# A change to a kernel

A Trainium2 kernel in raw Bass. Each change is traced through the code before it is run; then its result is given, and at the end why.

## The inputs

From the reference program:

~~~python
kernel_name = 'mk_gnn_preln_d2_gnn_r32_e87aa8'
~~~

The reference program's inputs, by name, type and shape:

~~~text
x: float32 [3125, 96]
src: int32 [53125]
dst: int32 [53125]
edge_attr_32: float32 [53125, 32]
L0_gnn_W: float32 [96, 96]
L0_gnn_B: float32 [96, 96]
L1_gnn_We: float32 [32, 96]
L1_gnn_be: float32 [96]
L1_gnn_W1: float32 [96, 96]
L1_gnn_b1: float32 [96]
L1_gnn_W2: float32 [96, 96]
L1_gnn_b2: float32 [96]
L1_gnn_gamma: float32 [96]
L1_gnn_beta: float32 [96]
~~~

## The kernel

This version passes the check below. Parts that the changes do not touch are left out, as marked.

~~~python
import concourse.bass as bass
from concourse import mybir
from contextlib import ExitStack
N_NODES = 3125
FEAT = 96
EDGE_FEAT = 32
N_EDGES = 53125
TILE = 128
TILES_PER_GROUP = 8
GROUP = TILE * TILES_PER_GROUP
N_GROUPS = -(-N_EDGES // GROUP)
N_TILES = N_GROUPS * TILES_PER_GROUP
PADDED_EDGES = N_TILES * TILE
LAST_TILE = (N_EDGES - 1) // TILE
LAST_ROWS = N_EDGES - LAST_TILE * TILE
SLOTS = 4
ROUNDS = N_GROUPS // SLOTS
WINDOW = 80
N_WINDOWS = -(-N_NODES // WINDOW)
DENSE_K = SLOTS - 1
SRC_BUFFERS = 4
# ... lines 22 to 27 stand in the diff
ROW = FEAT + 1
BANK = 512
CHUNK_BOUNDS = (0, 5, 10, 15, 20, 22, BLOCKS)
CHUNK_COMPLETE = (3, 6, 9, 12, 12, ROUNDS)
CHUNKS = [range(b0, b1) for b0, b1 in zip(CHUNK_BOUNDS, CHUNK_BOUNDS[1:])]
N_CHUNKS = len(CHUNKS)
STARTS = [0] + sorted(set(CHUNK_COMPLETE[:-1]))
SPANS = [(r0, r1, [c for c in range(N_CHUNKS) if CHUNK_COMPLETE[c] == r0])
         for r0, r1 in zip(STARTS, STARTS[1:] + [ROUNDS])]
SELF_TERMS = ((0,), (1,), (2,), (3, 4), (5,))
SELF_SECOND = [chunks[1] for chunks in SELF_TERMS if len(chunks) > 1]
DVE_BLOCKS = 1
# ... lines 40 to 46 stand in the diff
    return slice(CHUNKS[c].start * PARTS, CHUNKS[c].stop * PARTS)
def half_blocks(c, half):
    blocks = CHUNKS[c]
# ... lines 50 to 56 stand in the diff
    bf16 = mybir.dt.bfloat16
    ALU = mybir.AluOpType
    ACT = mybir.ActivationFunctionType
    AX = mybir.AxisListType.X
    tables = [nc.dram_tensor(f"feature_table{layer}", (N_NODES, FEAT), fp32, kind="Internal").ap()
              for layer in range(2)]
    def node_major(array):
        return array.rearrange("(b p) f -> p b f", p=PARTS)
    with ExitStack() as ctx:
        def sb(name, shape, dt=fp32):
            return ctx.enter_context(nc.sbuf_tensor(name, shape, dt))
# ... lines 68 to 73 stand in the diff
        mean_var = sb("mean_var", [PARTS, BLOCKS, 2])
        rstd = sb("rstd", [PARTS, BLOCKS])
        neg_mean_rstd = sb("neg_mean_rstd", [PARTS, BLOCKS])
        degree = sb("degree", [PARTS, BLOCKS])
        hT = sb("hT", [FEAT, N_NODES])
        r1T = sb("r1T", [FEAT, N_NODES])
        h2T_space = sb("h2T_space", [TILE, N_NODES])
        h2T = h2T_space[0:FEAT]
        h_rest = h2T_space[0:PARTS, 0:BLOCKS * FEAT].rearrange("p (b f) -> p b f", f=FEAT)
# ... lines 83 to 90 left out
        grp_min = sb("grp_min", [N_GROUPS, 1])
        grp_max = sb("grp_max", [N_GROUPS, 1])
        grp_early = sb("grp_early", [N_GROUPS, 1])
        grp_odd = sb("grp_odd", [N_GROUPS, 1])
        grp_diag = sb("grp_diag", [N_GROUPS, N_GROUPS])
# ... lines 96 to 112 stand in the diff
        h_parts = [sb(f"h_part{i}", [PARTS, BLOCKS, ROW], bf16) for i in range(3)]
        gate_in = sb("gate_in", [1, 1], i32)
        gate_out = sb("gate_out", [1, 1], i32)
        w_neigh_sb = sb("w_neigh_sb", [ROW, ROW])
        w_self_sb = sb("w_self_sb", [FEAT, FEAT])
        w_edge_sb = sb("w_edge_sb", [EDGE_FEAT + 1, FEAT])
        w1_sb = sb("w1_sb", [FEAT, FEAT])
        w2_sb = sb("w2_sb", [FEAT, FEAT])
# ... lines 121 to 125 left out
        eps_col = sb("eps_col", [TILE, 1])
        first_root = sb("first_root", [1, 1])
        psum = ctx.enter_context(nc.psum_tensor("psum", [TILE, 8, BANK], fp32))
        window_ps = [psum[:, 0, first:first + WINDOW] for first in (0, 2 * TILE, 3 * TILE)]
# ... lines 130 to 136 stand in the diff
        def half_columns(c, half):
            blocks = half_blocks(c, half)
            return slice(blocks.start * PARTS, blocks.stop * PARTS)
        def half_ps(bank, c, half):
            return psum[0:FEAT, bank, 0:len(half_blocks(c, half)) * PARTS]
        counts_ps = psum[0:WINDOW, 1:8, :].rearrange("d b n -> d (b n)")
        T_BLOCKS = 2 * BANK // WINDOW
        countsT_chunks = [(b, min(b + T_BLOCKS, BLOCKS)) for b in range(0, BLOCKS, T_BLOCKS)]
        def countsT_ps(n):
            b0, b1_ = countsT_chunks[n]
            bank = psum[0:PARTS, 1 + n, :].bitcast(fp16)
            return bank[:, 0:(b1_ - b0) * WINDOW].rearrange("s (b d) -> s b d", d=WINDOW)
# ... lines 149 to 156 stand in the diff
            if layer == 1:
                return half_ps((3, 5, 6, 7)[(2 * c + half) % 4], c, half)
            if c in SELF_SECOND:
                first = half * len(half_blocks(c, 0)) * PARTS
                return psum[0:FEAT, 5, first:first + len(half_blocks(c, half)) * PARTS]
            return half_ps(5 + half, c, half)
        x_loaded = [sem(f"x_loaded{c}") for c in range(N_CHUNKS)]
        src_loaded = sem("src_loaded")
# ... lines 165 to 171 stand in the diff
        consts_made = sem("consts_made")
        dve_step = sem("dve_step")
        gate_passed = sem("gate_passed")
        slot_ready = sem("slot_ready")
# ... lines 176 to 178 left out
        h_dve = sem("h_dve")
        h_act = sem("h_act")
# ... lines 181 to 190 left out
        scattered = [sem(f"scattered{layer}") for layer in range(2)]
# ... lines 192 to 205 left out
        pass_scattered = sem("pass_scattered")
# ... lines 207 to 210 left out
        edge_terms = sem("edge_terms")
        summed = sem("summed")
        message_ready = sem("message_ready")
# ... lines 214 to 217 left out
        h2_ready = sem("h2_ready")
# ... lines 219 to 225 left out
        b1_col, b2_col, gamma_col, beta_col = (vectors[:, i:i + 1] for i in range(4))
# ... lines 227 to 229 left out
        def _(sp):
            for c in range(N_CHUNKS):
                for p0, p1 in PART_SPANS:
                    sp.dma_start(x_sb[p0:p1, chunk_blocks(c)],
                                 node_major(x)[p0:p1, chunk_blocks(c)]).then_inc(x_loaded[c], 16)
            sp.dma_start(src_numbers[:], source_numbers.to_broadcast([TILE, SRC_PITCH])
                         ).then_inc(numbers_loaded, 16)
            for layer in range(2):
                for c in range(N_CHUNKS):
                    sp.wait_ge(h_dve, layer * N_CHUNKS + c + 1)
                    sp.wait_ge(h_act, layer * N_CHUNKS + c + 1)
                    for p0, p1 in PART_SPANS:
# ... lines 242 to 254 stand in the diff
                for p0, p1 in PART_SPANS:
                    sp.dma_start(node_major(out)[p0:p1, chunk_blocks(c)],
                                 x_mid[p0:p1, chunk_blocks(c)]).then_inc(out_written, 16)
            for written in (*table_written, out_written):
                sp.wait_ge(written, 32 * N_CHUNKS)
        @block.gpsimd
        def _(pool):
            nc.gpsimd.memset(gate_in[:], 0).then_inc(gate_passed, 1)
            pool.wait_ge(gate_passed, 1)
            nc.gpsimd.memset(edges[EDGE_FEAT:, :, :], 1.0).then_inc(sums_cleared, 1)
# ... lines 265 to 277 stand in the diff
                    ).then_inc(gathered[layer][k], 16)
            pool.wait_ge(table_written[0], 32 * N_CHUNKS)
            for k in range(DENSE_K):
                gather_group(0, 0, k)
            pool.wait_ge(routing_ready, 1)
            odd = pool.value_load(odd_i[0:1, 0:1], min_val=0, max_val=2 * N_GROUPS)
            with pool.If(odd):
                gather_group(0, 0, DENSE_K)
                with pool.Fori(1, ROUNDS) as r:
                    for k in range(SLOTS):
                        gather_group(0, r, k)
            with pool.Else():
                with pool.Fori(1, ROUNDS) as r:
# ... lines 291 to 299 stand in the diff
            def chained(instruction):
                steps[0] += 1
                instruction.then_inc(dve_step, 1)
                dve.wait_ge(dve_step, steps[0])
            def statistics(features, c):
                blocks = CHUNKS[c]
                for b in blocks:
                    last = nc.vector.bn_stats(block_stats[:, b], features[:, b])
                chained(last)
                for b in blocks:
                    last = nc.vector.bn_aggr(mean_var[:, b], block_stats[:, b])
                last.then_inc(var_ready, 1)
            def normalise(features, c, layer):
                here = chunk_blocks(c)
# ... lines 314 to 318 left out
                for b in own:
                    last = nc.vector.tensor_scalar(h[:, b], features[:, b], mean_var[:, b, 0:1], 0.0,
                                                   ALU.subtract, ALU.max)
                chained(last)
                for b in own:
                    last = nc.vector.tensor_scalar(h[:, b], h[:, b], rstd[:, b:b + 1], None, ALU.mult)
                last.then_inc(h_dve, 1)
# ... lines 326 to 343 left out
            nc.vector.tensor_copy(slot_idx[:].rearrange("p s t -> p (s t)"),
                                  src_idx[:, 0:SLOTS * TILES_PER_GROUP]).then_inc(slot_ready, SLOTS)
# ... lines 346 to 352 left out
            nc.vector.tensor_tensor(grp_odd[:], grp_odd[:], grp_early[:], ALU.add).then_inc(diag_ready, 1)
# ... lines 354 to 367 left out
            def make_onehot(dst_of_edge, made):
                shape = [TILE, TILES_PER_GROUP, WINDOW]
# ... lines 370 to 372 left out
            def source_onehot(tile, n):
                return nc.vector.tensor_scalar(src_onehot[:, n % SRC_BUFFERS], src_numbers[:], src_f[:, tile], None,
                                               ALU.is_equal).then_inc(src_onehot_ready, 1)
# ... lines 376 to 378 left out
            for j in range(SRC_BUFFERS):
                tile = DENSE_K * TILES_PER_GROUP + j
                source_onehot(slice(tile, tile + 1), j)
            def add_self_terms(chunks):
                for c in chunks:
# ... lines 384 to 397 stand in the diff
            def dense_onehots(r, tiles):
                group = r * SLOTS + DENSE_K
                if 0 in tiles:
                    make_onehot(dst_rel[:, bass.ds(group * TILES_PER_GROUP, TILES_PER_GROUP)],
                                dst_onehot).then_inc(dst_onehot_ready, 1)
                for j in tiles:
                    dve.wait_ge(src_onehot_free, r * TILES_PER_GROUP + j + 1)
                    source_onehot(bass.ds(group * TILES_PER_GROUP + j, 1), j)
            def split_features(i):
                dve.wait_ge(part_made, i + 1)
                nc.vector.tensor_tensor(h_rest[:], (h, h_rest)[i][:], h_parts[i][:, :, 0:FEAT],
                                        ALU.subtract).then_inc(rest_made, 1)
            def dense_round(r, span=None):
                begins = span is not None
                first, last = begins and r == 0, begins and r == ROUNDS - 1
# ... lines 413 to 427 left out
                group_onehot(0, r, 2)
                chunks = SPANS[span][2] if begins else []
                for c in chunks[:1]:
                    finish_chunk(0, c, general=False)
# ... lines 432 to 442 stand in the diff
                    dense_onehots(r + 1, range(SRC_BUFFERS))
            def refill_slot(group, k):
                nc.vector.tensor_copy(
                    slot_idx[:, k, :],
                    src_idx[:, bass.ds((group + SLOTS) * TILES_PER_GROUP, TILES_PER_GROUP)]
                ).then_inc(slot_ready, 1)
            def group_onehot(layer, r, k):
                group_tiles = bass.ds((r * SLOTS + k) * TILES_PER_GROUP, TILES_PER_GROUP)
# ... lines 451 to 457 stand in the diff
                    start = group_start(group)
# ... lines 459 to 467 stand in the diff
                        dve.wait_ge(window_added, r * SLOTS + (3 if k == 2 else k))
                    added = add_window(layer, start, window_ps[place(layer, k)])
                    if layer == 0:
                        added.then_inc(window_added, 1)
                else:
                    with dve.Fori(0, N_WINDOWS) as w:
                        passes = (layer * N_GROUPS + group) * N_WINDOWS + w
                        nc.vector.tensor_tensor(
                            dst_pass[:], dst_f[:, group_tiles],
                            windows_f[:, bass.ds(w, 1)].to_broadcast([TILE, TILES_PER_GROUP]),
                            ALU.subtract).then_inc(pass_shifted, 1)
                        dve.wait_ge(pass_shifted, passes + 1)
                        make_onehot(dst_pass[:], onehot[0]).then_inc(pass_onehot, 1)
                        dve.wait_ge(pass_scattered, passes + 1)
                        add_window(layer, w * WINDOW, window_ps[0])
                if layer == 0 or general:
                    refill_slot(group, k)
            def finish_chunk(layer, c, general):
                if layer == 1:
                    chained(nc.vector.drain())
                if layer == 0:
                    here = chunk_blocks(c)
# ... lines 490 to 493 left out
                    for i, b in enumerate(CHUNKS[c]):
                        last = nc.vector.scalar_tensor_tensor(
# ... lines 496 to 506 left out
                else:
                    dve.wait_ge(hT_copied, 4 * N_CHUNKS)
                    here = chunk_nodes(c)
                    nc.vector.tensor_tensor(hT[:, here], hT[:, here], sums[1][0:FEAT, here],
                                            ALU.add).then_inc(hT_summed, 1)
# ... lines 512 to 518 stand in the diff
            dve.wait_ge(sums_cleared, 3)
            def complete_sums():
                chained(nc.vector.drain())
                nc.vector.drain().then_inc(sums_done, 1)
            def run_layer(layer, general):
# ... lines 524 to 534 left out
                elif layer == 0:
                    for span, (r0, r1, chunks) in enumerate(SPANS):
                        dense_round(r0, span)
                        if r0 + 1 < r1:
                            with dve.Fori(r0 + 1, r1) as r:
                                dense_round(r)
# ... lines 541 to 553 stand in the diff
                with dve.If(odd):
                    run_layer(layer, general=True)
                after = steps[0]
                steps[0] = before
# ... lines 558 to 560 left out
            dve.wait_ge(h2_ready, 2 * N_CHUNKS)
# ... lines 562 to 566 left out
            nc.vector.tensor_tensor(bn_shift[:], beta_col, bn_shift[:], ALU.subtract).then_inc(bn_ready, 1)
            for c in range(N_CHUNKS):
                dve.wait_ge(result_done, c + 1)
                nc.vector.tensor_tensor(x_mid[:, chunk_blocks(c)], x_mid[:, chunk_blocks(c)],
                                        node_ps(RESULT_BANK + c, c, FEAT), ALU.add).then_inc(out_ready, 1)
        @block.scalar
        def _(act):
            act.dma_start(grp_i[:], dst_grouped).then_inc(grp_loaded, 16)
            act.dma_start(constants_sb[:], constants).then_inc(constants_loaded, 16)
            act.dma_start(src_idx[:, 0:N_TILES], src).then_inc(src_loaded, 16)
            act.dma_start(src_idx[:, N_TILES:], src[:, 0:SLOTS * TILES_PER_GROUP]).then_inc(src_loaded, 16)
            act.dma_start(dst_i[:], dst).then_inc(dst_loaded, 16)
            def deviations(layer, c):
                act.wait_ge(var_ready, layer * N_CHUNKS + c + 1)
                nc.scalar.activation(rstd[:, chunk_blocks(c)], mean_var[:, chunk_blocks(c), 1], ACT.Sqrt,
                                     bias=eps_col[0:PARTS]).then_inc(std_ready, 1)
            def normalise(features, layer, c):
                act.wait_ge(std_inv, layer * N_CHUNKS + c + 1)
                for b in CHUNKS[c][DVE_BLOCKS:]:
                    last = nc.scalar.activation(h[:, b], features[:, b], ACT.Relu, bias=neg_mean_rstd[:, b:b + 1],
                                                scale=rstd[:, b:b + 1])
                last.then_inc(h_act, 1)
            def copy_transposed(layer, chunks):
                for c in chunks:
                    for half in range(2):
                        halves = 2 if layer == 0 and c in SELF_SECOND else half + 1
                        act.wait_ge(transposed, 2 * (layer * N_CHUNKS + c) + halves)
                        nc.scalar.copy(hT[:, half_columns(c, half)],
                                       transposed_ps(layer, c, half)).then_inc(hT_copied, 1)
# ... lines 596 to 607 left out
            nc.scalar.copy(identity_h[:], identity[0:WINDOW, 0:WINDOW]).then_inc(identity_copied, 1)
            def round_part(i):
                if i > 0:
                    act.wait_ge(rest_made, i)
                nc.scalar.copy(h_parts[i][:, :, 0:FEAT], (h if i == 0 else h_rest)[:]).then_inc(part_made, 1)
            def copy_counts(r):
                act.wait_ge(counted, r + 1)
                nc.scalar.copy(counts[:], counts_ps[:, 0:N_NODES]).then_inc(counts_copied, 1)
                act.wait_ge(countsT_done, r + 1)
                for n, (b0, b1_) in enumerate(countsT_chunks):
                    last = nc.scalar.copy(countsT[:, b0:b1_], countsT_ps(n))
                last.then_inc(countsT_copied, 1)
# ... lines 620 to 625 stand in the diff
                copy_transposed(0, range(N_CHUNKS))
# ... lines 627 to 645 stand in the diff
                for half in range(2):
# ... lines 647 to 656 stand in the diff
                with act.Fori(0, N_GROUPS) as group:
                    relu_messages(group)
                for c in range(N_CHUNKS):
                    hidden_layer(c)
            with act.Else():
# ... lines 662 to 669 stand in the diff
            act.wait_ge(bn_ready, 1)
            act.wait_ge(mm2_done, 2 * N_CHUNKS)
            for c in range(N_CHUNKS):
                here = chunk_nodes(c)
# ... lines 674 to 676 left out
        def _(pe):
            def transpose_h(layer, c):
                pe.wait_ge(h_dve, layer * N_CHUNKS + c + 1)
                pe.wait_ge(h_act, layer * N_CHUNKS + c + 1)
                for half in range(2):
                    if layer == 1 and c >= 2:
                        pe.wait_ge(hT_copied, 2 * (N_CHUNKS + c - 2) + half + 1)
                    place = transposed_ps(layer, c, half)
                    for j, b in enumerate(half_blocks(c, half)):
                        last = nc.tensor.transpose(place[:, j * PARTS:(j + 1) * PARTS], h[:, b, :],
                                                   identity[0:PARTS, 0:PARTS])
                    last.then_inc(transposed, 1)
# ... lines 689 to 699 left out
            def self_term(c):
                pe.wait_ge(weights_loaded, 16 * N_WEIGHTS)
                pe.wait_ge(hT_copied, 2 * (c + 1))
                for j, b in enumerate(CHUNKS[c]):
                    last = nc.tensor.matmul(node_ps(self_bank(c), c, FEAT)[:, j, :],
# ... lines 705 to 744 stand in the diff
                    if c > 0:
                        pe.wait_ge(node_sums_read, c)
                    for j, b in enumerate(CHUNKS[c]):
                        last = nc.tensor.matmul(node_ps(SUMS_BANK, c, ROW)[:, j, :],
                                                sums[0][:, b * PARTS:(b + 1) * PARTS],
                                                w_neigh_sb[:], start=True, stop=True)
# ... lines 751 to 764 stand in the diff
                for j in range(TILES_PER_GROUP):
                    pe.wait_ge(src_onehot_ready, r * TILES_PER_GROUP + j + 1)
                    for first in range(0, N_NODES, BANK):
                        here = slice(first, min(first + BANK, N_NODES))
                        last = nc.tensor.matmul(counts_ps[:, here], dst_onehot[:, j, :],
                                                src_onehot[:, j % SRC_BUFFERS, here],
                                                start=(j == 0), stop=(j == TILES_PER_GROUP - 1))
                    last.then_inc(src_onehot_free, 1)
                nc.tensor.drain().then_inc(counted, 1)
            def transpose_counts(r):
                pe.wait_ge(identity_copied, 1)
                pe.wait_ge(counts_copied, r + 1)
                for n, (b0, b1_) in enumerate(countsT_chunks):
                    for b in range(b0, b1_):
                        last = nc.tensor.transpose(countsT_ps(n)[:, b - b0, :],
                                                   counts[:, b * PARTS:(b + 1) * PARTS], identity_h[:])
                last.then_inc(countsT_done, 1)
            def multiply_counts(r):
                pe.wait_ge(part_made, 3)
                pe.wait_ge(countsT_copied, r + 1)
                for b in range(BLOCKS):
                    for i, part in enumerate(h_parts):
                        last = nc.tensor.matmul(dense_ps, part[:, b, :], countsT[:, b, :],
                                                start=(b == 0 and i == 0), stop=(b == BLOCKS - 1 and i == 2))
                last.then_inc(dense_done, 1)
            def dense_round(r, span=None):
                own, complete_chunks = ((), ()) if span is None else (SELF_TERMS[span], SPANS[span][2])
                first = span == 0
# ... lines 793 to 812 left out
            odd = pe.value_load(odd_i[0:1, 0:1], min_val=0, max_val=2 * N_GROUPS)
            for layer in range(2):
# ... lines 815 to 818 left out
                with pe.If(odd):
# ... lines 820 to 823 left out
                    with pe.Fori(0, ROUNDS) as r:
                        for k in range(SLOTS):
                            scatter_group(layer, r, k, general=True)
# ... lines 827 to 832 stand in the diff
                            if r0 + 1 < r1:
                                with pe.Fori(r0 + 1, r1) as r:
                                    dense_round(r)
# ... lines 836 to 844 stand in the diff
            for c in range(N_CHUNKS):
                pe.wait_ge(resultT_ready, c + 1)
                for j, b in enumerate(CHUNKS[c]):
                    last = nc.tensor.transpose(node_ps(RESULT_BANK + c, c, FEAT)[:, j, :],
                                               r1T[:, b * PARTS:(b + 1) * PARTS],
                                               identity[0:FEAT, 0:FEAT])
                last.then_inc(result_done, 1)
def kernel(x, src, dst, edge_attr_32, L0_gnn_W, L0_gnn_B, L1_gnn_We, L1_gnn_be, L1_gnn_W1, L1_gnn_b1,
# ... lines 853 to 856 left out
    pad = PADDED_EDGES - N_EDGES
    src_p = np.pad(np.asarray(src), (0, pad))
    dst_p = np.pad(np.asarray(dst), (0, pad), mode="edge")
    edge_p = np.pad(np.asarray(edge_attr_32), ((0, pad), (0, 0)))
    arrays = {
# ... lines 862 to 873 left out
        "b2": np.asarray(L1_gnn_b2).reshape(FEAT, 1),
        "gamma": np.asarray(L1_gnn_gamma).reshape(FEAT, 1),
        "beta": np.asarray(L1_gnn_beta).reshape(FEAT, 1),
    }
# ... lines 878 to 887 stand in the diff
            for name, a in arrays.items()]
    out = nc.dram_tensor("out", (N_NODES, FEAT), mybir.dt.float32, kind="ExternalOutput").ap()
    gnn_two_layers(nc, *args, out)
    result = run_bass_kernel_spmd(nc, [arrays], core_ids=[0])
    return result.results[0]["out"]
~~~

## The check

Each version is built for the chip and then run in the instruction-level simulator with its race detector on. The run must end, and the outputs must be finite and agree with the reference within bounds. A version can fail by a data race, a semaphore race, a deadlock, NaN or inf, wrong values, a read of memory that it has not written, or a refusal by the build. The simulator fills memory that was never written with NaN and refuses most reads of bytes that still belong to an earlier tile.

## Change 1, to the kernel above

~~~diff
--- before.py
+++ after.py
@@ -22,6 +22,11 @@
 SRC_PITCH = N_NODES + N_NODES % 2
 SRC_SHIFT = N_NODES // 2
 assert GROUP <= 2048 and SRC_SHIFT < 2048 and N_NODES - SRC_SHIFT < 2048
+PULLED = (1, 1, 1, 1)
+MOST_PULLED = max(PULLED)
+PULL_PLACES = MOST_PULLED + min(PULLED)
+EDGE_SLOTS = 2
+assert max(PULLED[1::2]) == min(PULLED) and N_GROUPS % EDGE_SLOTS == 0
 PARTS = 125
 PART_SPANS = ((0, 112), (112, PARTS))
 BLOCKS = N_NODES // PARTS
@@ -40,7 +45,7 @@
 EPS = 1e-5
 assert N_GROUPS == SLOTS * ROUNDS and BLOCKS * PARTS == N_NODES and LAST_TILE == N_TILES - 1
 assert max(len(blocks) for blocks in CHUNKS) * ROW <= BANK
-CONSTANT_WIDTHS = (TILE, WINDOW, N_WINDOWS, 1)
+CONSTANT_WIDTHS = (TILE, WINDOW, N_WINDOWS, 1, BLOCKS)
 def chunk_blocks(c):
     return slice(CHUNKS[c].start, CHUNKS[c].stop)
 def chunk_nodes(c):
@@ -50,7 +55,7 @@
     middle = blocks.start + (len(blocks) + 1) // 2
     return range(middle, blocks.stop) if half else range(blocks.start, middle)
 def gnn_two_layers(nc, x, src, dst, dst_grouped, edge_attr, w_neigh, w_self, w_edge, b_edge,
-                   w1, b1, w2, b2, gamma, beta, constants, source_numbers, out):
+                   w1, b1, w2, b2, gamma, beta, constants, source_numbers, pulled_sources, out):
     fp32 = mybir.dt.float32
     i32 = mybir.dt.int32
     fp16 = mybir.dt.float16
@@ -68,6 +73,9 @@
         def sem(name):
             return ctx.enter_context(nc.semaphore(name))
         x_sb = sb("x_sb", [PARTS, BLOCKS, FEAT])
+        x_halves = x_sb[:].rearrange("p b f -> p (b f)").bitcast(bf16).rearrange("p (b i f) -> p b i f", i=2, f=FEAT)
+        h1_part2 = sb("h1_part2", [PARTS, BLOCKS, FEAT], bf16)
+        h1_parts = [x_halves[:, :, 0, :], x_halves[:, :, 1, :], h1_part2[:]]
         x_mid = sb("x_mid", [PARTS, BLOCKS, FEAT])
         h = sb("h", [PARTS, BLOCKS, FEAT])
         block_stats = sb("block_stats", [PARTS, BLOCKS, 6])
@@ -96,17 +104,20 @@
         starts_i = sb("starts_i", [1, N_GROUPS], i32)
         odd_i = sb("odd_i", [1, 1], i32)
         constants_sb = sb("constants_sb", [TILE, sum(CONSTANT_WIDTHS)])
-        identity, columns_f, windows_f, complete = (
-            constants_sb[:, sum(CONSTANT_WIDTHS[:i]):sum(CONSTANT_WIDTHS[:i + 1])] for i in range(4))
+        identity, columns_f, windows_f, complete, own_nodes = (
+            constants_sb[:, sum(CONSTANT_WIDTHS[:i]):sum(CONSTANT_WIDTHS[:i + 1])] for i in range(len(CONSTANT_WIDTHS)))
         ones = sb("ones", [N_GROUPS, TILE])
         rows = sb("rows", [TILE, SLOTS, TILES_PER_GROUP, ROW])
         onehot = [sb(f"onehot{i}", [TILE, TILES_PER_GROUP, WINDOW]) for i in range(DENSE_K)]
         message = sb("message", [TILE, TILES_PER_GROUP, FEAT])
-        edges = sb("edges", [EDGE_FEAT + 1, SLOTS, GROUP])
+        edges = sb("edges", [EDGE_FEAT + 1, EDGE_SLOTS, GROUP])
         src_f = sb("src_f", [TILE, N_TILES])
         src_numbers = sb("src_numbers", [TILE, SRC_PITCH], fp16)
         src_onehot = sb("src_onehot", [TILE, SRC_BUFFERS, SRC_PITCH], fp16)
         dst_onehot = sb("dst_onehot", [TILE, TILES_PER_GROUP, WINDOW], fp16)
+        pulled_src = sb("pulled_src", [PARTS, SLOTS, MOST_PULLED * TILE], i32)
+        pull_onehot = src_onehot[0:PARTS].rearrange("p t n -> p (t n)")[:, 0:PULL_PLACES * BLOCKS * TILE].rearrange(
+            "p (i b e) -> p i b e", i=PULL_PLACES, b=BLOCKS)
         identity_h = sb("identity_h", [WINDOW, WINDOW], fp16)
         counts = sb("counts", [WINDOW, N_NODES], fp16)
         countsT = sb("countsT", [PARTS, BLOCKS, WINDOW], fp16)
@@ -130,7 +141,8 @@
         starts_ps = psum[:, 0, TILE:TILE + N_GROUPS]
         odd_ps = psum[:, 0, TILE + N_GROUPS:TILE + N_GROUPS + 1]
         half_tiles = TILES_PER_GROUP // 2
-        edge_ps = [psum[:, 1 + half, 0:half_tiles * FEAT] for half in range(2)]
+        edge_ps = [[psum[:, bank + half, 0:half_tiles * FEAT].rearrange("p (t f) -> p t f", f=FEAT)
+                    for half in range(2)] for bank in (1, 3)]
         def node_ps(bank, c, width):
             bank = psum[0:PARTS, bank, :]
             return bank[:, 0:len(CHUNKS[c]) * width].rearrange("p (b f) -> p b f", f=width)
@@ -149,8 +161,11 @@
         dense_ps = psum[0:ROW, 7, 2 * TILE:2 * TILE + WINDOW]
         assert len(countsT_chunks) < 7 and N_NODES <= 6 * BANK + 2 * TILE
         SUMS_BANK, RESULT_BANK = 4, 2
+        mm1_banks, mm2_banks = (5, 6), (7, 5)
         def place(layer, k):
             return k if layer == 0 else k % 2
+        def pull_place(k):
+            return k % 2 * MOST_PULLED
         def self_bank(c):
             return 5 if c in SELF_SECOND else 6
         def transposed_ps(layer, c, half):
@@ -165,7 +180,11 @@
         dst_loaded = sem("dst_loaded")
         grp_loaded = sem("grp_loaded")
         weights_loaded = sem("weights_loaded")
-        edges_loaded = [sem(f"edges_loaded{k}") for k in range(SLOTS)]
+        edges_loaded = [sem(f"edges_loaded{k}") for k in range(EDGE_SLOTS)]
+        pulled_src_loaded = [sem(f"pulled_src_loaded{k}") for k in range(SLOTS)]
+        pull_onehots = sem("pull_onehots")
+        h1_part = [sem(f"h1_part{i}") for i in range(3)]
+        h1_rest = [sem(f"h1_rest{i}") for i in range(2)]
         gathered = [[sem(f"gathered{layer}_{k}") for k in range(SLOTS)] for layer in range(2)]
         constants_loaded = sem("constants_loaded")
         eps_made = sem("eps_made")
@@ -242,13 +261,13 @@
                         sp.dma_start(node_major(tables[layer])[p0:p1, chunk_blocks(c)],
                                      h[p0:p1, chunk_blocks(c)]).then_inc(table_written[layer], 16)
                 if layer == 0:
-                    for k in range(SLOTS):
+                    for k in range(EDGE_SLOTS):
                         sp.dma_start(edges[0:EDGE_FEAT, k, :], edge_attr[k]).then_inc(edges_loaded[k], 16)
-            with sp.Fori(1, ROUNDS) as r:
-                for k in range(SLOTS):
-                    sp.wait_ge(edge_terms, (r - 1) * SLOTS + k + 1)
+            with sp.Fori(1, N_GROUPS // EDGE_SLOTS) as n:
+                for k in range(EDGE_SLOTS):
+                    sp.wait_ge(edge_terms, (n - 1) * EDGE_SLOTS + k + 1)
                     sp.dma_start(edges[0:EDGE_FEAT, k, :],
-                                 edge_attr[bass.ds(r * SLOTS + k, 1)].rearrange("g f e -> (g f) e")
+                                 edge_attr[bass.ds(n * EDGE_SLOTS + k, 1)].rearrange("g f e -> (g f) e")
                                  ).then_inc(edges_loaded[k], 16)
             for c in range(N_CHUNKS):
                 sp.wait_ge(out_ready, c + 1)
@@ -265,13 +284,13 @@
             for layer in range(2):
                 pool.wait_ge(sums_cleared, layer + 1)
                 nc.gpsimd.memset(sums[layer][:], 0.0).then_inc(sums_cleared, 1)
-            def gather_group(layer, r, k):
+            def gather_group(layer, r, k, tiles=TILES_PER_GROUP):
                 if k % 2 == 0:
                     pool.wait_ge(gate_passed, (layer * N_GROUPS + r * SLOTS + k) // 2 + 1)
                     pool.wait_ge(slot_ready, layer * N_GROUPS + r * SLOTS + k + 2)
                     nc.gpsimd.tensor_tensor(gate_out[:], gate_in[:], gate_in[:],
                                             ALU.add).then_inc(gate_passed, 1)
-                for j in range(TILES_PER_GROUP):
+                for j in range(tiles):
                     nc.gpsimd.indirect_dma_start(
                         out=rows[:, k, j, 0:FEAT], out_offset=None, in_=tables[layer],
                         in_offset=bass.IndirectOffsetOnAxis(ap=slot_idx[:, k, j:j + 1], axis=0),
@@ -291,9 +310,14 @@
                     for k in range(DENSE_K):
                         gather_group(0, r, k)
             pool.wait_ge(table_written[1], 32 * N_CHUNKS)
-            with pool.Fori(0, ROUNDS) as r:
-                for k in range(SLOTS):
-                    gather_group(1, r, k)
+            with pool.If(odd):
+                with pool.Fori(0, ROUNDS) as r:
+                    for k in range(SLOTS):
+                        gather_group(1, r, k)
+            with pool.Else():
+                with pool.Fori(0, ROUNDS) as r:
+                    for k in range(SLOTS):
+                        gather_group(1, r, k, TILES_PER_GROUP - PULLED[k])
         @block.vector
         def _(dve):
             steps = [0]
@@ -384,14 +408,31 @@
                     dve.wait_ge(self_done, c + 1)
                     nc.vector.tensor_tensor(x_mid[:, chunk_blocks(c)], x_sb[:, chunk_blocks(c)],
                                             node_ps(self_bank(c), c, FEAT), ALU.add).then_inc(self_added, 1)
-            def add_edge_terms(group, k, r):
-                dve.wait_ge(gathered[1][k], (r + 1) * 16 * TILES_PER_GROUP)
+            def add_edge_terms(group, k, r, general):
+                tiles = TILES_PER_GROUP - (0 if general else PULLED[k])
+                dve.wait_ge(gathered[1][k], (r + 1) * 16 * tiles)
                 dve.wait_ge(edge_terms, group + 1)
                 for half in range(2):
-                    tiles = slice(half * half_tiles, (half + 1) * half_tiles)
+                    here = slice(half * half_tiles, min((half + 1) * half_tiles, tiles))
                     nc.vector.tensor_tensor(
-                        message[:, tiles], rows[:, k, tiles, 0:FEAT],
-                        edge_ps[half].rearrange("p (t f) -> p t f", f=FEAT), ALU.add).then_inc(summed, 1)
+                        message[:, here], rows[:, k, here, 0:FEAT],
+                        edge_ps[0 if general else k % 2][half][:, 0:here.stop - here.start],
+                        ALU.add).then_inc(summed, 1)
+            def make_pull_onehot(r, k):
+                dve.wait_ge(pulled_src_loaded[k], (r + 1) * 16)
+                shape = [PARTS, BLOCKS, TILE]
+                for i in range(PULLED[k]):
+                    first = (MOST_PULLED - PULLED[k] + i) * TILE
+                    last = nc.vector.tensor_tensor(
+                        pull_onehot[:, pull_place(k) + i],
+                        pulled_src[:, k, first:first + TILE].rearrange("p (o e) -> p o e", o=1).to_broadcast(shape),
+                        own_nodes[0:PARTS].rearrange("p (b o) -> p b o", o=1).to_broadcast(shape), ALU.is_equal)
+                last.then_inc(pull_onehots, 1)
+            def split_h1(i, c):
+                here = chunk_blocks(c)
+                dve.wait_ge(h1_part[i], c + 1)
+                nc.vector.tensor_tensor(h_rest[:, here], (h, h_rest)[i][:, here], h1_parts[i][:, here],
+                                        ALU.subtract).then_inc(h1_rest[i], 1)
             def add_window(layer, start, made):
                 window = sums[layer][:, bass.ds(start, WINDOW)]
                 return nc.vector.tensor_tensor(window, window, made[0:ROW], ALU.add)
@@ -432,11 +473,15 @@
                 scatter_group(0, r, 1, general=False)
                 for c in chunks[1:]:
                     finish_chunk(0, c, general=False)
+                for c in chunks:
+                    split_h1(0, c)
                 start = group_start(r * SLOTS + DENSE_K)
                 dve.wait_ge(dense_done, r + 1)
                 dve.wait_ge(window_added, r * SLOTS + 2)
                 add_window(0, start, dense_ps).then_inc(window_added, 1)
                 nc.vector.drain().then_inc(slot_ready, 1)
+                for c in chunks:
+                    split_h1(1, c)
                 if begins:
                     add_self_terms(SELF_TERMS[span])
                 if not last:
@@ -451,7 +496,7 @@
                 make_onehot(dst_rel[:, group_tiles], onehot[place(layer, k)]).then_inc(onehot_ready[layer], 1)
             def group_start(group):
                 return dve.value_load(starts_i[0:1, bass.ds(group, 1)], min_val=0, max_val=N_NODES - 1)
-            def scatter_group(layer, r, k, general, first=False):
+            def scatter_group(layer, r, k, general, first=False, last=False):
                 group = r * SLOTS + k
                 group_tiles = bass.ds(group * TILES_PER_GROUP, TILES_PER_GROUP)
                 if not general:
@@ -459,9 +504,13 @@
                     if layer == 1:
                         group_onehot(layer, r, k)
                 if layer == 1:
-                    add_edge_terms(group, k, r)
+                    add_edge_terms(group, k, r, general)
                     if not general:
                         refill_slot(group, k)
+                        if k < 2:
+                            make_pull_onehot(r, k + 2)
+                        elif not last:
+                            make_pull_onehot(r + 1, k - 2)
                 if not general:
                     dve.wait_ge(scattered[layer], (r * DENSE_K + k if layer == 0 else group) + 1)
                     if layer == 0 and not first:
@@ -512,7 +561,7 @@
                     for half in range(2):
                         dve.wait_ge(mm2_done, 2 * c + half + 1)
                         cols = h2T[:, half_columns(c, half)]
-                        chained(nc.vector.tensor_scalar(cols, half_ps(5 + half, c, half), b2_col, None, ALU.add))
+                        chained(nc.vector.tensor_scalar(cols, half_ps(mm2_banks[half], c, half), b2_col, None, ALU.add))
                         nc.vector.bn_stats(bn_parts[:, 2 * c + half, :], cols).then_inc(h2_ready, 1)
             odd = dve.value_load(odd_i[0:1, 0:1], min_val=0, max_val=2 * N_GROUPS)
             dve.wait_ge(weights_loaded, 16 * N_WEIGHTS)
@@ -541,13 +590,21 @@
                     scatter_group(0, ROUNDS - 1, DENSE_K - 1, general=False)
                     complete_sums()
                     finish_chunk(0, N_CHUNKS - 1, general)
+                    for k in range(2):
+                        make_pull_onehot(0, k)
+                    for i in range(2):
+                        split_h1(i, N_CHUNKS - 1)
                 else:
                     for r0, r1, chunks in SPANS:
                         for c in chunks:
                             finish_chunk(layer, c, general)
-                        with dve.Fori(r0, r1) as r:
+                        if r0 + 1 < r1:
+                            with dve.Fori(r0, r1) as r:
+                                for k in range(SLOTS):
+                                    scatter_group(layer, r, k, general=False)
+                        else:
                             for k in range(SLOTS):
-                                scatter_group(layer, r, k, general=False)
+                                scatter_group(layer, r0, k, general=False, last=True)
                     finish_chunk(layer, N_CHUNKS - 1, general)
             for layer in range(2):
                 before = steps[0]
@@ -620,6 +677,15 @@
             def finish_features(c):
                 deviations(1, c)
                 normalise(x_mid, 1, c)
+            def h1_round(i, c):
+                here = chunk_blocks(c)
+                if i == 0:
+                    act.wait_ge(h_dve, N_CHUNKS + c + 1)
+                    act.wait_ge(h_act, N_CHUNKS + c + 1)
+                    act.wait_ge(self_added, c + 1)
+                else:
+                    act.wait_ge(h1_rest[i - 1], c + 1)
+                nc.scalar.copy(h1_parts[i][:, here], (h if i == 0 else h_rest)[:, here]).then_inc(h1_part[i], 1)
             act.wait_ge(routing_ready, 1)
             odd = act.value_load(odd_i[0:1, 0:1], min_val=0, max_val=2 * N_GROUPS)
             with act.If(odd):
@@ -627,19 +693,30 @@
                 for c in range(N_CHUNKS):
                     finish_features(c)
             with act.Else():
+                for k in range(SLOTS):
+                    act.dma_start(pulled_src[:, k, :],
+                                  pulled_sources[k:k + 1].to_broadcast([PARTS, MOST_PULLED * TILE])
+                                  ).then_inc(pulled_src_loaded[k], 16)
                 act.wait_ge(h_dve, N_CHUNKS)
                 act.wait_ge(h_act, N_CHUNKS)
                 for i in range(3):
                     round_part(i)
                 for span, (r0, r1, chunks) in enumerate(SPANS):
                     copy_counts(r0)
-                    copy_transposed(0, SELF_TERMS[span])
+                    copy_transposed(0, SELF_TERMS[span][:1])
                     for c in chunks:
                         finish_features(c)
+                        h1_round(0, c)
+                    copy_transposed(0, SELF_TERMS[span][1:])
+                    for i in (1, 2):
+                        for c in chunks:
+                            h1_round(i, c)
                     if r0 + 1 < r1:
                         with act.Fori(r0 + 1, r1) as r:
                             copy_counts(r)
                 finish_features(N_CHUNKS - 1)
+                for i in range(3):
+                    h1_round(i, N_CHUNKS - 1)
             act.wait_ge(self_done, N_CHUNKS)
             copy_transposed(1, range(N_CHUNKS))
             def relu_messages(group):
@@ -647,10 +724,25 @@
                     tiles = slice(half * half_tiles, (half + 1) * half_tiles)
                     act.wait_ge(summed, 2 * group + half + 1)
                     nc.scalar.activation(message[:, tiles], message[:, tiles], ACT.Relu).then_inc(message_ready, 1)
+            def load_pulled_sources(r, k):
+                act.dma_start(pulled_src[:, k, :],
+                              pulled_sources[bass.ds(r * SLOTS + k, 1)].to_broadcast([PARTS, MOST_PULLED * TILE])
+                              ).then_inc(pulled_src_loaded[k], 16)
+            def finish_messages(r, k):
+                group = r * SLOTS + k
+                tiles = TILES_PER_GROUP - PULLED[k]
+                for half in range(2):
+                    here = slice(half * half_tiles, min((half + 1) * half_tiles, tiles))
+                    act.wait_ge(summed, 2 * group + half + 1)
+                    nc.scalar.activation(message[:, here], message[:, here], ACT.Relu).then_inc(message_ready, 1)
+                nc.scalar.activation(message[:, tiles:], edge_ps[k % 2][1][:, tiles - half_tiles:],
+                                     ACT.Relu).then_inc(message_ready, 1)
+                act.wait_ge(pull_onehots, group + 1)
+                load_pulled_sources(r + 1, k)
             def hidden_layer(c):
                 for half in range(2):
                     act.wait_ge(mm1_done, 2 * c + half + 1)
-                    nc.scalar.activation(r1T[:, half_columns(c, half)], half_ps(3 + half, c, half), ACT.Relu,
+                    nc.scalar.activation(r1T[:, half_columns(c, half)], half_ps(mm1_banks[half], c, half), ACT.Relu,
                                          bias=b1_col).then_inc(r1_ready, 1)
             act.wait_ge(weights_loaded, 16 * N_WEIGHTS)
             with act.If(odd):
@@ -662,8 +754,9 @@
                 for r0, r1, chunks in SPANS:
                     for c in chunks:
                         hidden_layer(c)
-                    with act.Fori(r0 * SLOTS, r1 * SLOTS) as group:
-                        relu_messages(group)
+                    with act.Fori(r0, r1) as r:
+                        for k in range(SLOTS):
+                            finish_messages(r, k)
                 hidden_layer(N_CHUNKS - 1)
             act.wait_ge(bn_var, 1)
             nc.scalar.activation(bn_scale[:], bn[:, 1:2], ACT.Sqrt, bias=eps_col[0:FEAT]).then_inc(bn_std, 1)
@@ -705,40 +798,55 @@
                                             hT[:, b * PARTS:(b + 1) * PARTS], w_self_sb[:],
                                             start=True, stop=True)
                 last.then_inc(self_done, 1)
-            def scatter(width, lhs, here, counter, halfway=None):
+            def scatter(width, lhs, here, counter, later):
                 for j in range(TILES_PER_GROUP):
-                    if halfway and j == half_tiles:
-                        pe.wait_ge(*halfway)
+                    if j in later:
+                        pe.wait_ge(*later[j])
                     last = nc.tensor.matmul(window_ps[here][0:width], lhs(j), onehot[here][:, j, :],
                                             start=(j == 0), stop=(j == TILES_PER_GROUP - 1))
                 last.then_inc(counter, 1)
+            def edge_products(r, k, general):
+                pe.wait_ge(edges_loaded[k % EDGE_SLOTS], (r * (SLOTS // EDGE_SLOTS) + k // EDGE_SLOTS + 1) * 16)
+                gathered_tiles = TILES_PER_GROUP - (0 if general else PULLED[k])
+                terms = edge_ps[0 if general else k % 2]
+                for j in range(TILES_PER_GROUP):
+                    half, tile = divmod(j, half_tiles)
+                    last = nc.tensor.matmul(terms[half][:, tile], edges[:, k % EDGE_SLOTS, j * TILE:(j + 1) * TILE],
+                                            w_edge_sb[:], start=True, stop=(j < gathered_tiles))
+                    if j == gathered_tiles:
+                        pe.wait_ge(pull_onehots, r * SLOTS + k + 1)
+                    if j >= gathered_tiles:
+                        for b in range(BLOCKS):
+                            for i, part in enumerate(h1_parts):
+                                last = nc.tensor.matmul(
+                                    terms[half][:, tile], pull_onehot[:, pull_place(k) + j - gathered_tiles, b, :],
+                                    part[:, b, :], start=False, stop=(b == BLOCKS - 1 and i == 2))
+                last.then_inc(edge_terms, 1)
             def scatter_group(layer, r, k, general, first=False):
                 group = r * SLOTS + k
                 if layer == 0:
                     lhs, lhs_there = (lambda j: rows[:, k, j, :]), (gathered[0][k], (r + 1) * 16 * TILES_PER_GROUP)
-                    halfway = None
+                    later = {}
                 else:
-                    pe.wait_ge(edges_loaded[k], (r + 1) * 16)
-                    for j in range(TILES_PER_GROUP):
-                        half, tile = divmod(j, half_tiles)
-                        last = nc.tensor.matmul(edge_ps[half][:, tile * FEAT:(tile + 1) * FEAT],
-                                                edges[:, k, j * TILE:(j + 1) * TILE], w_edge_sb[:],
-                                                start=True, stop=True)
-                    last.then_inc(edge_terms, 1)
-                    lhs, lhs_there = (lambda j: message[:, j, :]), (message_ready, 2 * group + 1)
-                    halfway = (message_ready, 2 * group + 2)
+                    if general:
+                        edge_products(r, k, general)
+                    steps = 2 if general else 3
+                    lhs, lhs_there = (lambda j: message[:, j, :]), (message_ready, steps * group + 1)
+                    later = {half_tiles: (message_ready, steps * group + 2)}
+                    if not general:
+                        later[TILES_PER_GROUP - PULLED[k]] = (message_ready, steps * group + 3)
                 width = ROW if layer == 0 else FEAT
                 if not general:
                     pe.wait_ge(*lhs_there)
                     pe.wait_ge(onehot_ready[layer], (r * DENSE_K + k if layer == 0 else group) + 1)
                     if layer == 0 and not first:
                         pe.wait_ge(window_added, r * SLOTS + k)
-                    scatter(width, lhs, place(layer, k), scattered[layer], halfway)
+                    scatter(width, lhs, place(layer, k), scattered[layer], later)
                 else:
                     with pe.Fori(0, N_WINDOWS) as w:
                         pe.wait_ge(*lhs_there)
                         pe.wait_ge(pass_onehot, (layer * N_GROUPS + group) * N_WINDOWS + w + 1)
-                        scatter(width, lhs, 0, pass_scattered, halfway)
+                        scatter(width, lhs, 0, pass_scattered, later)
             def finish_chunk(layer, c):
                 if layer == 0:
                     pe.wait_ge(sums_done, [r1 for _, r1, _ in SPANS].index(CHUNK_COMPLETE[c]) + 1)
@@ -751,14 +859,14 @@
                     last.then_inc(neigh_done, 1)
                 else:
                     pe.wait_ge(hT_summed, c + 1)
+                    if c > 0:
+                        pe.wait_ge(h2_ready, 2 * c)
                     for half in range(2):
-                        nc.tensor.matmul(half_ps(3 + half, c, half), w1_sb[:], hT[:, half_columns(c, half)],
+                        nc.tensor.matmul(half_ps(mm1_banks[half], c, half), w1_sb[:], hT[:, half_columns(c, half)],
                                          start=True, stop=True).then_inc(mm1_done, 1)
                     for half in range(2):
                         pe.wait_ge(r1_ready, 2 * c + half + 1)
-                        if c > 0:
-                            pe.wait_ge(h2_ready, 2 * c)
-                        nc.tensor.matmul(half_ps(5 + half, c, half), w2_sb[:], r1T[:, half_columns(c, half)],
+                        nc.tensor.matmul(half_ps(mm2_banks[half], c, half), w2_sb[:], r1T[:, half_columns(c, half)],
                                          start=True, stop=True).then_inc(mm2_done, 1)
             def count_edges(r):
                 pe.wait_ge(dst_onehot_ready, r + 1)
@@ -827,6 +935,9 @@
                     for c in range(N_CHUNKS):
                         finish_chunk(layer, c)
                 with pe.Else():
+                    if layer == 1:
+                        pe.wait_ge(h1_part[2], N_CHUNKS)
+                        edge_products(0, 0, general=False)
                     for span, (r0, r1, chunks) in enumerate(SPANS):
                         if layer == 0:
                             dense_round(r0, span)
@@ -836,9 +947,16 @@
                         else:
                             for c in chunks:
                                 finish_chunk(1, c)
-                            with pe.Fori(r0, r1) as r:
+                            if r0 + 1 < r1:
+                                with pe.Fori(r0, r1) as r:
+                                    for k in range(SLOTS):
+                                        edge_products(*((r, k + 1) if k + 1 < SLOTS else (r + 1, 0)), general=False)
+                                        scatter_group(1, r, k, general=False)
+                            else:
                                 for k in range(SLOTS):
-                                    scatter_group(1, r, k, general=False)
+                                    if k + 1 < SLOTS:
+                                        edge_products(r0, k + 1, general=False)
+                                    scatter_group(1, r0, k, general=False)
                     if layer == 0:
                         scatter_group(0, ROUNDS - 1, DENSE_K - 1, general=False)
                     finish_chunk(layer, N_CHUNKS - 1)
@@ -878,10 +996,12 @@
     groups = np.arange(TILE)
     complete_before = sum(len(CHUNKS[c]) * PARTS * (groups >= CHUNK_COMPLETE[c] * SLOTS)
                           for c in range(N_CHUNKS - 1))
+    nodes = np.arange(BLOCKS) * PARTS + groups[:, None]
     arrays["constants"] = np.concatenate([
         np.eye(TILE), np.tile(np.arange(WINDOW), (TILE, 1)), np.tile(np.arange(N_WINDOWS) * WINDOW, (TILE, 1)),
-        complete_before[:, None]], axis=1).astype(np.float32)
+        complete_before[:, None], nodes], axis=1).astype(np.float32)
     arrays["source_numbers"] = (np.arange(SRC_PITCH) - SRC_SHIFT).astype(np.float16).reshape(1, SRC_PITCH)
+    arrays["pulled_sources"] = np.pad(src_p.reshape(N_GROUPS, GROUP)[:, -MOST_PULLED * TILE:], ((0, SLOTS), (0, 0)))
     arrays = {name: np.ascontiguousarray(a) for name, a in arrays.items()}
     nc = bacc.Bacc("TRN2", target_bir_lowering=False, num_devices=1)
     args = [nc.dram_tensor(name, a.shape, mybir.dt.from_np(a.dtype), kind="ExternalInput").ap()
~~~

### Trace

**Step 1. The hunks in order.**
- Constants: `PULLED` all 1, so `MOST_PULLED` is 1, `PULL_PLACES` is 2 and `EDGE_SLOTS` is 2. `own_nodes` is a fifth constant.
- SBUF: `x_halves` aliases `x_sb`, and `pull_onehot` aliases `src_onehot`. `h1_part2` and `pulled_src` are new. `edges` shrinks to two slots.
- PSUM: `edge_ps` becomes banks 1,2 (even k) and 3,4 (odd k). mm1 moves to banks 5,6 and mm2 to 7,5. `transposed_ps` is untouched.
- Semaphores: `edges_loaded` has two; `pulled_src_loaded`, `pull_onehots`, `h1_part` and `h1_rest` are new.
- SP: edge loads run modulo 2. Pool: layer 1 gathers 7 tiles, 8 in the general path.
- DVE: `add_edge_terms`, `make_pull_onehot`, `split_h1`, last-round split.
- ACT: `h1_round`, reordered `copy_transposed`, `finish_messages`, source loads.
- PE: `edge_products` one group ahead, scatter waits, mm banks.
- Host: `nodes` and `pulled_sources`.

**Step 2. Edge slots.** There are 52 groups and 13 rounds. SP loops n=1..25. At n=1, k=0 it waits `edge_terms` >= 1; at n=25, k=1 it waits for 50. PE for (r,k) waits `(r*2 + k//2 + 1)*16`: (0,2) wants 32 on semaphore 0, and (12,3) wants 26*16 on semaphore 1. Loads per slot: 1+25=26. The counts agree. `edge_terms` rises on the group's last matmul, and matmuls complete in program order, so the slot is free by then.

**Step 3. Gather counts.** Pool issues 7 DMAs per group, and DVE waits `(r + 1) * 16 * tiles` with tiles=7. `here` for half 1 is 4:7, and the PSUM operand is `0:3`. Shapes match. Tile 7 of `rows` is not read in this branch. The odd branch keeps 8 on both sides.

**Step 4. One-hot places.** DVE makes (0,0) and (0,1) at the end of layer 0, then (r,2),(r,3),(r+1,0),(r+1,1). `pull_onehots` is therefore group+1 in order, and the last round with `last=True` stops at 52. Does (r,k+2) overwrite a place PE still reads? DVE has passed `dve.wait_ge(edge_terms, group + 1)`, which closes it. The alias holds 2*25*128=6400 elements of 12504; the last dense read of `src_onehot` precedes `dve.wait_ge(dense_done, r + 1)` at r=12.

**Step 5. Source loads.** ACT refills `pulled_src[:, k]` only after `pull_onehots >= group+1`, and DVE waits `(r+1)*16` on slot k's own semaphore. For r=12 the row is up to 55, inside 52+4 padded rows. is_equal compares int32 values below 3125 with fp32, which is exact in fp32.

**Step 6. The bf16 parts.** Does `h1_parts[0]` overwrite live `x_sb`? Block b's halves stay inside block b, and ACT waits `self_added >= c+1`, the last reader. Round 1 waits `h1_rest[0]`, round 2 waits `h1_rest[1]`. The second `h_rest` subtraction waits `h1_part[1]`, which is ordered behind the first. `h_rest` shares bytes with `h2T`, but PE waits `h1_part[2]` for all six chunks before layer 1's matmuls. Closed.

**Step 7. Cycle check, layer 0.** At span 4, ACT does features and round 0 for chunks 3 and 4. DVE finishes both chunks before `split_h1(0, ...)`. Rounds 1 and 2 wait on splits, the second behind `dense_done`, which needs the `copy_counts(12)` already issued. At span 3 the copy of chunk 4 follows round 0 of chunk 2; the matching PE order is in lines 793-812, left out, so nothing is decided there.

**Step 8. Steady state of layer 1.** PE at (r,k) issues products for group+1, then scatters group. The scatter waits `3*group+1`, `+2` at j=4 and `+3` at j=7. ACT's third increment is its read of bank 2 or 4, so products for group+2 on those banks come after it. DVE's reads precede `summed`, which precedes the ACT read. `message` is rewritten only after `scattered`. At k=3 PE needs `pull_onehots` = 4(r+1)+1, made by DVE at k=2. No cycle.

**Step 9. mm banks.** mm2 half 1 writes bank 5 after `r1_ready >= 2c+2`, when both mm1 reads are done. The next chunk's mm1 waits `h2_ready >= 2c+2`. Closed.

**Step 10. First trip of layer 1 on banks 3 and 4.** Who last used them? Bank 4 held chunk 5's node sums; `h1_part[2] >= 6` lies behind the DVE read. Bank 3 is used by `transposed_ps`: `half_ps((3, 5, 6, 7)[(2 * c + half) % 4], c, half)`. For c=4, half 0 the index is 8%4=0, so bank 3, partitions 0:96, columns 0:125. ACT reads it in `copy_transposed(1, range(N_CHUNKS))`, raising `hT_copied` to 12+8+1=21.

Which wait makes PE hold for 21? `transpose_h(1, 5)` waits `2 * (N_CHUNKS + c - 2) + half + 1`, which is 19 and 20: chunk 3's copies only. Then `pe.wait_ge(h1_part[2], N_CHUNKS)`: ACT issues `h1_round(2, 5)` before it starts `copy_transposed(1, ...)`, so this orders nothing. `edge_products(0, 0)` waits `edges_loaded[0]` >= 16 and `pull_onehots` >= 1, neither behind the copies. Span 0 has no chunks, so `finish_chunk(1, ...)`, with its `hT_summed` wait behind all of `hT_copied`, is not met.

Next comes `edge_products(0, 1)`: `edges_loaded[1]` >= 16, satisfied by an SP load from layer 0, then a matmul into `edge_ps[1][0]`, bank 3, columns 0:96. Its `pull_onehots` wait comes only at tile 7. `message_ready` is waited on only in the scatter afterwards.

**Step 11. Was that ordering needed before?** The old products wrote banks 1 and 2, which the transposes avoid, and the old mm1 on bank 3 stood behind `hT_summed`. The old code therefore needed no wait here. Lines 815-818 precede the branch and are left out; a wait on `hT_copied` there would order it, but no printed line does. The Trainium skill's PSUM page says two engines on one bank and quadrant must be semaphore-guarded, a PE write against an ACT read included. The roughly 80 matmuls between make a real overlap unlikely, but elapsed time is not an order.

**Step 12. Remaining places.** SBUF: `edges` gives back 8192 bytes per partition, against 4800+2048+100 added. fp16 one-hot times bf16 part matches the operand pair in `multiply_counts`. Tile 7's start flag comes after its bank's other tiles are finished, so cleared bits lose no sum.

**Step 13. Forecast.** The counts and the pipeline hold. The one open access is `edge_products(0, 1)` writing bank 3 against ACT's copy of chunk 4, half 0. It lies on the normal path and would be reported as a data race, unless a line left out orders it.

Verdict before the run: it fails with a data race (chance of passing: 40 in 100).

### Result

The version failed with a semaphore race.

~~~text
SemaphoreRace: The program ends on core 0 but no engine of the core is ordered after these semaphore increments. Wait for each on core 0 before the program ends (a plain Pool drain also waits for Pool's own DMAs):
  semaphore $112 pulled_src_loaded0: Activation (I-5074) (incremented it to 224)
  semaphore $113 pulled_src_loaded1: Activation (I-5081) (incremented it to 224)
  semaphore $114 pulled_src_loaded2: Activation (I-5088) (incremented it to 224)
  semaphore $115 pulled_src_loaded3: Activation (I-5095) (incremented it to 224)
~~~

## Trying a fix

The message says that the program ends with nothing ordered after each of the four `pulled_src_loaded` semaphores reaching 224. ACT loads every slot once at the start of its `Else` branch. `finish_messages` then calls `load_pulled_sources(r + 1, k)` in all 13 rounds, so a slot gets 14 loads, and 14*16 is 224. DVE's `make_pull_onehot` runs for rounds 0 to 12 only, so its largest wait is 13*16 = 208. The added call in `finish_messages` leaves the load at r=12, from a padded row, unawaited. A repair must count that load or omit it. One wait per slot on ACT, inside the same branch, counts it without splitting the `Fori`. The two `edges_loaded` semaphores have no such surplus: 26 loads each, all awaited.

~~~diff
--- before.py
+++ after.py
@@ -759,4 +759,6 @@
                             finish_messages(r, k)
                 hidden_layer(N_CHUNKS - 1)
+                for k in range(SLOTS):
+                    act.wait_ge(pulled_src_loaded[k], (ROUNDS + 1) * 16)
             act.wait_ge(bn_var, 1)
             nc.scalar.activation(bn_scale[:], bn[:, 1:2], ACT.Sqrt, bias=eps_col[0:FEAT]).then_inc(bn_std, 1)
~~~

ACT issues 14 loads per slot before the new waits, so each wait for 224 is met and orders ACT after the last increment. The odd branch issues none of these loads and has no such wait. The waits depend on no other engine, so they add no cycle. The remaining risk is the bank 3 access of step 10, which this patch leaves alone; the message names no data race, so a left-out wait likely orders it. Chance of passing: 85 in 100.

The patched version passed the check.

The run confirms that an awaited fourteenth load per slot satisfies the check; the patched version was not run on a chip. The patch cures the fault but keeps four transfers that nothing reads, and ACT holds for them before `bn_var`. Dropping the loads at r=12 would also do. The forecast's wait for step 10 is a guess at left-out lines.

## Why change 1 failed

The deciding rule is the message's: some engine must be ordered after every DMA's increment before the program ends. Before the change these four semaphores did not exist. The edge loads in `sp.Fori(1, ROUNDS)` stopped at round 12, and each was awaited by PE.

On a chip (not run), this run's output would not suffer: the rows are in bounds and nothing reads that data afterwards. Whether an increment landing after the end would disturb a later run is settled neither by the printed code nor by the skill pages.

The trace in hindsight. Step 5 stopped short: what it states is true, but it missed the fault. It noted "For r=12 the row is up to 55, inside 52+4 padded rows", so the extra load was in view, but it tested only bounds and slot reuse. It did not ask whether every load has a matching wait; step 2 did make that count for the edge loads (26 against 26*16). Step 4 even wrote that the last round "stops at 52", so no group 52 to 55 exists to consume the last four loads. Step 13's "The counts and the pipeline hold" is therefore false as to the counts.

Step 10's suspicion on bank 3 is not what the message reports, so the verdict forecast a failure rightly but named the wrong fault. The patched version leaves those lines alone and has the same access, and the check accepted it. The printed lines show no order for it. The byte and row counts of steps 5 and 12 recount correctly.

To carry over. When a change adds a prefetch loop that loads for the next round, total the increments of each load semaphore over all trips and compare with the largest wait: a last-trip prefetch that nobody consumes leaves an unwaited DMA at program end unless some engine is ordered after its increment, even if its address is padded to be legal.
